# A change to a kernel

A Trainium2 kernel in Tile. Each change is traced through the code before it is run; then its result is given, and at the end why.

## The inputs

The reference program's inputs, by name, type and shape:

~~~text
r_user: int32 [16384]
r_hist: int32 [200, 16384]
r_item: int32 [16384]
r_cate: int32 [16384]
L0_rec_u_emb: float32 [100000, 64]
L0_rec_i_emb: float32 [100000, 64]
L0_rec_c_emb: float32 [1000, 64]
L0_rec_au_W1: float32 [256, 36]
L0_rec_au_b1: float32 [36]
L0_rec_au_alpha: float32 [36]
L0_rec_au_W2: float32 [36, 1]
L0_rec_au_b2: float32 [1]
L0_rec_W1: float32 [256, 80]
L0_rec_b1: float32 [80]
L0_rec_alpha1: float32 [80]
L0_rec_W2: float32 [80, 40]
L0_rec_b2: float32 [40]
L0_rec_alpha2: float32 [40]
L0_rec_W3: float32 [40, 2]
L0_rec_b3: float32 [2]
~~~

## The kernel

This version passes the check below.

~~~python
from contextlib import ExitStack
import concourse.bass as bass
import concourse.tile as tile
from concourse import mybir
from concourse.bass import ds, ts
from concourse._compat import with_exitstack
F32 = mybir.dt.float32
I32 = mybir.dt.int32
AF = mybir.ActivationFunctionType
ALU = mybir.AluOpType
PSUM = bass.MemoryType.PSUM
P = 128
D = 64
EPS = 1e-8
CH = 512
S = 32
CD = 2 * CH
LPB = 24
LAND = 12
EVERY = 4
ROW = 4 * 2 * D
U8 = mybir.dt.uint8
EARLY = 4
IDX = 2
XI = 2
@with_exitstack
def din_kernel(
    ctx: ExitStack,
    tc: tile.TileContext,
    r_user: bass.AP,
    r_hist: bass.AP,
    r_item: bass.AP,
    r_cate: bass.AP,
    u_emb: bass.AP,
    i_emb: bass.AP,
    c_emb: bass.AP,
    au_W1: bass.AP,
    au_b1: bass.AP,
    au_alpha: bass.AP,
    au_W2: bass.AP,
    au_b2: bass.AP,
    W1: bass.AP,
    b1: bass.AP,
    alpha1: bass.AP,
    W2: bass.AP,
    b2: bass.AP,
    alpha2: bass.AP,
    W3: bass.AP,
    b3: bass.AP,
    out: bass.AP,
):
    nc = tc.nc
    L, B = r_hist.shape
    NT = B // P
    TD = 2 * CD // P
    ND = NT // TD
    V = i_emb.shape[0]
    A = au_W1.shape[1]
    Z1, Z2, ZO = W1.shape[1], W2.shape[1], W3.shape[1]
    const = ctx.enter_context(tc.tile_pool(name="const", bufs=1))
    small = ctx.enter_context(tc.tile_pool(name="small", bufs=2))
    psum = ctx.enter_context(tc.tile_pool(name="psum", bufs=1, space=PSUM))
    dram = ctx.enter_context(tc.tile_pool(name="dram", bufs=1, space=bass.MemoryType.DRAM))
    def col(v):
        return v.rearrange("(p o) -> p o", o=1)
    def quarter(e, g, n=S):
        return slice((2 * e + g) * S, (2 * e + g) * S + n)
    eps = const.tile([P, 1], F32, name="eps")
    nc.vector.memset(eps, EPS)
    parts = [(0, S), (S, A - S)]
    start = ctx.enter_context(ExitStack())
    pre = start.enter_context(tc.tile_pool(name="pre", bufs=3))
    once = start.enter_context(tc.tile_pool(name="once", bufs=1))
    blk_h = once.tile([P, P], F32, name="blk_h")
    blk_i = once.tile([P, P], F32, name="blk_i")
    blk_m = const.tile([P, P], F32, name="blk_m")
    au_w = once.tile([P, 4, A], F32, name="au_w")
    au_bias = const.tile([P, 1], F32, name="au_bias")
    au_al = const.tile([P, 1], F32, name="au_al")
    au_1al = const.tile([P, 1], F32, name="au_1al")
    au_w2 = const.tile([P, 1], F32, name="au_w2")
    au_bias2 = const.tile([P, 1], F32, name="au_bias2")
    for t in (blk_h, blk_i, blk_m, au_bias, au_al, au_w2):
        nc.vector.memset(t, 0.0)
    nc.sync.dma_start(au_bias2, au_b2.partition_broadcast(P))
    for e in range(2):
        rows = au_W1.rearrange("(g d) a -> d g a", d=D)[e * S : (e + 1) * S]
        for g in range(2):
            r = quarter(e, g)
            nc.sync.dma_start(au_w[r], rows)
            for q, (a0, n) in enumerate(parts):
                c, a = quarter(q, g, n), slice(a0, a0 + n)
                nc.vector.tensor_add(blk_h[r, c], au_w[r, 0, a], au_w[r, 2, a])
                nc.vector.tensor_sub(blk_i[r, c], au_w[r, 1, a], au_w[r, 2, a])
                nc.vector.tensor_copy(blk_m[r, c], au_w[r, 3, a])
    for g in range(2):
        for q, (a0, n) in enumerate(parts):
            r, a = quarter(q, g, n), slice(a0, a0 + n)
            nc.sync.dma_start(au_bias[r], col(au_b1)[a])
            nc.sync.dma_start(au_al[r], col(au_alpha)[a])
            nc.sync.dma_start(au_w2[r], au_W2[a])
    nc.vector.tensor_scalar(au_1al, au_al, -1.0, 1.0, ALU.mult, ALU.add)
    nc.vector.tensor_mul(au_1al, au_1al, au_w2)
    nc.vector.tensor_mul(au_al, au_al, au_w2)
    itT = const.tile([P, ND, CD], F32, name="itT")
    cur = const.tile([P, NT, D], F32, name="cur")
    nc.vector.memset(cur, 0.0)
    land = [const.tile([P, TD, 2 * D], F32, name=f"land{i}") for i in range(EARLY)]
    idx = [const.tile([P, NT], I32, name=f"idx{i}") for i in range(IDX)]
    side = [const.tile([P, 2 * D], F32, name=f"side{i}") for i in range(2)]
    addr = [const.tile([1, ND // EVERY, P], I32, name=f"addr{i}") for i in range(IDX)]
    stats = [const.tile([P, 2 * ND, nc.vector.BN_STATS_DIM], F32, name=f"st{i}") for i in range(2)]
    rstds = [const.tile([P, 1], F32, name=f"rs{i}") for i in range(2)]
    shifts = [const.tile([P, 1], F32, name=f"sh{i}") for i in range(2)]
    px, pz = (psum.tile([P, CD], F32, name=n) for n in ("px", "pz"))
    ph = psum.tile([P, CD], F32, name="ph")
    pg = psum.tile([P, CD], F32, name="pg")
    table = dram.tile([V, 2 * D], F32, name="table")
    xi = dram.tile([ND, P, CD], F32, name="xi")
    ucT = dram.tile([2, ND, P, CD], F32, name="ucT")
    ZA = D
    ZB = Z1 - ZA
    J = P // (2 * ZB)
    w1a = const.tile([P, 4, P], F32, name="w1a")
    w1b = const.tile([P, 4, P + 2 * ZB * (J - 1)], F32, name="w1b")
    za, zb, z2 = (
        [const.tile([n, 1], F32, name=f"{m}{i}") for i in ("b", "al", "1al")]
        for m, n in (("za", P), ("zb", P), ("z2", 2 * Z2))
    )
    bias3 = const.tile([S, ZO], F32, name="bias3")
    mean_of = {
        n: const.tile([n * m, n * m], F32, name=f"mean{n}") for n, m in ((ZA, 2), (ZB, 2 * J), (Z2, 2))
    }
    zstats = [
        const.tile([n, m, nc.vector.BN_STATS_DIM], F32, name=f"zst{i}")
        for i, (n, m) in enumerate(((P, 2 * ND), (P, 2 * ND // J), (2 * Z2, 2 * ND)))
    ]
    zbase = dram.tile([ND + ND // J, P, CD], F32, name="zbase")
    for n, t in mean_of.items():
        m = t.shape[0] // n
        unit = once.tile([n, m, n], F32, name=f"unit{n}")
        nc.vector.memset(unit, 0.0)
        nc.gpsimd.affine_select(
            out=unit, in_=unit, compare_op=ALU.not_equal, fill=1.0, base=0,
            pattern=[[0, m], [-1, n]], channel_multiplier=1,
        )
        unit = unit.rearrange("u m v -> u (m v)")
        nc.tensor.matmul(ph[: n * m, : n * m], unit, unit, start=True, stop=True)
        nc.vector.tensor_scalar_mul(t, ph[: n * m, : n * m], 1.0 / m)
    def load_head_weights():
        for t in (w1a, w1b):
            nc.vector.memset(t, 0.0)
        for g in range(2):
            for e in range(2):
                rows = W1.rearrange("(f d) z -> d f z", d=D)[e * S : (e + 1) * S]
                nc.sync.dma_start(w1a[quarter(e, g), :, ts(g, ZA)], rows[:, :, :ZA])
                z0 = 2 * ZB * (J - 1) + ZB * g
                nc.sync.dma_start(w1b[quarter(e, g), :, z0 : z0 + ZB], rows[:, :, ZA:])
        nc.sync.dma_start(bias3, b3.partition_broadcast(S))
        for i, (v, w) in enumerate(((b1, b2), (alpha1, alpha2))):
            for g in range(2):
                nc.sync.dma_start(za[i][ts(g, ZA)], col(v)[:ZA])
                nc.sync.dma_start(z2[i][ts(g, Z2)], col(w))
            for m in range(2 * J):
                nc.sync.dma_start(zb[i][ts(m, ZB)], col(v)[ZA:])
        for t in (za, zb, z2):
            nc.vector.tensor_scalar(t[2], t[1], -1.0, 1.0, ALU.mult, ALU.add)
    def gather(dst, ids, rows):
        for n in range(ids.shape[1]):
            nc.gpsimd.indirect_dma_start(
                out=dst[:, n, :],
                out_offset=None,
                in_=rows,
                in_offset=bass.IndirectOffsetOnAxis(ap=ids[:, n : n + 1], axis=0),
            )
    def load_ids(t, ids):
        nc.sync.dma_start(t, ids.rearrange("(p n) -> p n", n=NT))
    def load_hist_ids(i, l):
        ids = r_hist[ds(l, 1), :]
        nc.sync.dma_start(idx[i], ids.rearrange("l (p n) -> p (l n)", n=NT))
        with nc.allow_non_contiguous_dma(reason="one index of each partition"):
            nc.sync.dma_start(
                addr[i], ids.rearrange("l (p c n) -> l c n p", p=P, n=EVERY * TD)[:, :, EVERY * TD - 1]
            )
    def to_addresses(i):
        nc.vector.tensor_scalar_mul(addr[i], addr[i], ROW)
    def has_side(k):
        return k % EVERY == EVERY - 1
    def by_tile(t, i):
        return t[:, ts(i, CH)].rearrange("p (n t) -> p n t", t=S)
    def transpose(dst, rows, n=TD):
        for i in range(2):
            for e in range(2):
                nc.vector.transpose(
                    by_tile(dst[ts(e, D)], i)[:, :n], rows[ts(i, D), :n, ts(e, S)]
                )
    def transpose_back(rows, src, n=TD):
        for i in range(2):
            for e in range(2):
                nc.vector.transpose(
                    rows[ts(i, D), :n, ts(e, S)], by_tile(src[ts(e, D)], i)[:, :n]
                )
    def layer(dst, pairs, n=CH, onto=False):
        for i in range(2):
            cols = slice(i * CH, i * CH + n)
            for j, (lhsT, rhs) in enumerate(pairs):
                nc.tensor.matmul(
                    dst[:, cols], lhsT, rhs[:, cols],
                    start=(j == 0 and not onto), stop=(j == len(pairs) - 1),
                    skip_group_check=onto,
                )
    def scale_and_shift(mean, var, n, rstd=None, shift=None):
        std = small.tile([P, 1], F32, tag="std", name="std")
        nc.scalar.activation(std[:n], var, AF.Sqrt, bias=eps[:n])
        if rstd is None:
            rstd = small.tile([P, 1], F32, tag="rstd", name="rstd")
            shift = small.tile([P, 1], F32, tag="shift", name="shift")
        nc.vector.reciprocal(rstd[:n], std[:n])
        nc.vector.scalar_tensor_tensor(shift[:n], mean, -1.0, rstd[:n], ALU.mult, ALU.mult)
        return rstd[:n], shift[:n]
    ids = [once.tile([P, NT], I32, name=f"ids{i}") for i in range(3)]
    for t, v in zip(ids, (r_item, r_user, r_cate)):
        load_ids(t, v)
    load_hist_ids(0, 0)
    per = V // P
    rest = V - P * per
    grid = i_emb[: P * per].rearrange("(p n) d -> p n d", n=per)
    grid_out = table[: P * per].rearrange("(p n) d -> p n d", n=per)
    blocks = [(n0, min(TD, per - n0)) for n0 in range(0, per, TD)]
    if blocks[-1][1] == TD and rest:
        blocks.append((per, 0))
    tabs = {}
    def table_rows(b):
        n0, n = blocks[b]
        tab = pre.tile([P, TD, 2 * D], F32, tag="tab", name="tab")
        m = n
        if n:
            nc.sync.dma_start(tab[:, :n, :D], grid[:, n0 : n0 + n])
        if b == len(blocks) - 1 and rest:
            nc.vector.memset(tab[:, n, :D], 0.0)
            nc.sync.dma_start(tab[:rest, n, :D], i_emb[P * per :])
            m = n + 1
        rT = pre.tile([P, CD], F32, tag="rT", name="rT")
        transpose(rT, tab, m)
        layer((px, pz)[b % 2], [(blk_h, rT)], n=m * S)
        tabs[b] = tab, m
    def table_store(b):
        n0, n = blocks[b]
        tab, m = tabs.pop(b)
        transpose_back(tab[:, :, D:], (px, pz)[b % 2], m)
        if n:
            nc.scalar.dma_start(grid_out[:, n0 : n0 + n], tab[:, :n])
        if m > n:
            nc.scalar.dma_start(table[P * per :], tab[:rest, n])
    def fetch_one(j):
        c, k = j % ND, j // ND
        gather(land[j % EARLY][:, :, :D], ids[k][:, ts(c, TD)], (i_emb, u_emb, c_emb)[k])
    def keep_one(j):
        c, k = j % ND, j // ND
        if k == 0:
            transpose(itT[:, c], land[j % EARLY])
            layer(ph, [(blk_i, itT[:, c])])
            t = pre.tile([P, CD], F32, tag="t", name="t")
            nc.scalar.activation(t, ph, AF.Identity, bias=au_bias)
            nc.scalar.dma_start(xi[c], t)
        else:
            t = pre.tile([P, CD], F32, tag="t", name="t")
            transpose(t, land[j % EARLY])
            nc.scalar.dma_start(ucT[k - 1, c], t)
    with tc.manual_schedule():
        done = 0
        for j in range(3 * ND + 1):
            if j < 3 * ND:
                fetch_one(j)
            while done < len(blocks) + 1 and done < 2 * j + 2 + j // 12:
                if done < len(blocks):
                    table_rows(done)
                if done:
                    table_store(done - 1)
                done += 1
            if j:
                keep_one(j - 1)
        while done < len(blocks) + 1:
            if done < len(blocks):
                table_rows(done)
            table_store(done - 1)
            done += 1
        load_head_weights()
    start.close()
    with ExitStack() as main:
        ring = main.enter_context(tc.tile_pool(name="ring", bufs=1))
        land += [
            ring.tile([P, TD, 2 * D], F32, name=f"land{i}") for i in range(EARLY, LAND)
        ]
        hx = [ring.tile([P, 2, CD], F32, name=f"hx{i}") for i in range(2)]
        xit = [ring.tile([P, CD], F32, name=f"xit{i}") for i in range(XI)]
        zt = ring.tile([P, 2, CD], F32, name="zt")
        for k in range(-10, 0):
            nc.vector.memset(land[k % LAND], 0.0)
        for t in hx:
            nc.vector.memset(t, 0.0)
        layer(px, [(blk_m, hx[0][:, 0])])
        nc.vector.bn_stats(stats[-1 % 2][:, 0, :], hx[0][:, 0, :CH])
        for c in range(1, 2 * ND):
            nc.vector.tensor_copy(stats[-1 % 2][:, c, :], stats[-1 % 2][:, 0, :])
        for i in range(2):
            nc.vector.memset(rstds[i], 0.0)
            nc.vector.memset(shifts[i], 0.0)
        nc.sync.dma_start(xit[-1 % XI], xi[ND - 1])
        flat = table.rearrange("v d -> (v d)").bitcast(U8)
        def rows_by_address(m, part):
            l, c = divmod(m, ND // EVERY)
            dst = side[m % 2].bitcast(U8)
            n = P // EVERY
            _, at = nc.values_load_multi_w_load_instructions(
                addr[l % IDX][:, c, ts(part, n)],
                engines=(mybir.EngineType.Activation,), min_val=0, max_val=ROW * (V - 1),
                skip_runtime_bounds_check_because="the DMA checks the address against the table",
            )
            for j, a in enumerate(at):
                p = part * n + j
                nc.scalar.dma_start(dst[p : p + 1], flat[ds(a, ROW)].rearrange("(o d) -> o d", o=1))
        def by_row(t):
            return t.rearrange("p (n d) -> p n d", d=D)
        def x_of(k):
            return land[k % LAND][:, :, D:]
        def fetch(k):
            l, c = divmod(k, ND)
            n = TD - has_side(k)
            gather(land[k % LAND][:, :n], idx[l % IDX][:, c * TD : c * TD + n], table)
            nc.sync.dma_start(xit[k % XI], xi[c])
        def turn(k):
            rows = land[k % LAND].rearrange("p n (s e c) -> p n s e c", s=2, e=2)
            for i in range(2):
                for e in range(2):
                    dst = hx[k % 2][ts(e, D), :, ts(i, CH)]
                    nc.vector.transpose(
                        dst.rearrange("p s (n t) -> p n s t", t=S), rows[ts(i, D), :, :, e]
                    )
        def product(k):
            hm = hx[k % 2][:, 0]
            nc.vector.tensor_mul(hm, ph, itT[:, k % ND])
            layer(px, [(blk_m, hm)], onto=True)
        def hidden(k):
            l, c = divmod(k, ND)
            nc.vector.tensor_add(x_of(k), by_row(px), by_row(hx[k % 2][:, 1]))
            for i in range(2):
                nc.vector.bn_stats(
                    stats[l % 2][:, 2 * c + i, :], x_of(k)[:, ts(i, TD // 2)]
                )
        def weigh(k):
            nc.vector.tensor_mul(by_row(pg), by_row(pg), x_of(k))
            yT = hx[k % 2][:, 0]
            nc.vector.transpose(yT, pg)
            r = small.tile([P, 2, TD], F32, tag="r", name="r")
            nc.vector.tensor_reduce(
                r, yT.rearrange("p (i n u) -> p i n u", i=2, u=S), mybir.AxisListType.X, ALU.add
            )
            r1 = small.tile([D, 2, TD], F32, tag="r1", name="r1")
            nc.vector.tensor_copy(r1, r[D:])
            w = ph[:, :TD]
            for i in range(2):
                nc.vector.scalar_tensor_tensor(
                    w[ts(i, D)], r[:D, i], au_bias2[:D], r1[:, i], ALU.add, ALU.add
                )
            c = k % ND
            rows = land[k % LAND][:, :, :D]
            nc.vector.tensor_mul(by_row(pg), rows, w.unsqueeze(2).to_broadcast([P, TD, D]))
            nc.vector.tensor_add(cur[:, ts(c, TD)], by_row(pg), cur[:, ts(c, TD)])
        def moments(l):
            i = l % 2
            mv = small.tile([P, 2], F32, tag="mv", name="mv")
            nc.vector.bn_aggr(mv, stats[i].rearrange("p c s -> p (c s)"))
            other = small.tile([P, 2], F32, tag="other", name="other")
            for q in range(2):
                for g in range(2):
                    nc.vector.tensor_copy(other[quarter(q, g)], mv[quarter(q, 1 - g)])
            total = small.tile([P, 2], F32, tag="total", name="total")
            nc.vector.tensor_add(total, mv, other)
            mean = small.tile([P, 1], F32, tag="mean", name="mean")
            nc.vector.tensor_scalar_mul(mean, total[:, 0:1], 0.5)
            dev = small.tile([P, 1], F32, tag="dev", name="dev")
            nc.vector.tensor_sub(dev, mv[:, 0:1], mean)
            half = small.tile([P, 1], F32, tag="half", name="half")
            nc.vector.tensor_scalar_mul(half, total[:, 1:2], 0.5)
            var = small.tile([P, 1], F32, tag="var", name="var")
            nc.vector.scalar_tensor_tensor(var, dev, dev, half, ALU.mult, ALU.add)
            scale_and_shift(mean, var, P, rstds[i], shifts[i])
        def step(k, last=None):
            def has(j):
                return last is None or j <= last
            if has(k):
                fetch(k)
            if has(k - 10):
                i = (k - 10) // ND % 2
                nc.scalar.activation(
                    by_row(pg), x_of(k - 10), AF.Sigmoid, bias=shifts[i], scale=rstds[i]
                )
                nc.scalar.activation(pg, pg, AF.Identity, bias=au_al, scale=au_1al)
            if has(k - 1):
                turn(k - 1)
                nc.scalar.copy(ph, hx[(k - 1) % 2][:, 0])
            if has(k - 2):
                hidden(k - 2)
            if has(k - 1):
                nc.scalar.copy(px, xit[(k - 1) % XI])
                product(k - 1)
            if has(k - 2) and (k - 2) % ND == ND - 1:
                moments((k - 2) // ND)
            if k % ND == 2 and has(k + ND):
                to_addresses((k // ND + 1) % IDX)
            if has(k + EVERY):
                m, part = divmod(k, EVERY)
                rows_by_address(m + 1, part)
            if has(k) and has_side(k):
                nc.scalar.copy(land[k % LAND][:, TD - 1], side[k // EVERY % 2])
            if has(k - 10):
                weigh(k - 10)
        def fetch_ids(k, l0, n):
            l, c = divmod(k, ND)
            if c == 0 and l + 1 < n:
                load_hist_ids((l + 1) % IDX, l0 + l + 1)
        def window(j):
            return slice(2 * ZB * (J - 1 - j), 2 * ZB * (J - 1 - j) + P)
        def base_of_layer1():
            for rest in (False, True):
                for c in range(ND):
                    j = c % J if rest else 0
                    last = not rest or j == J - 1
                    for i in range(2):
                        nc.sync.dma_start(zt[:, i], ucT[i, c])
                    for f, t in ((1, itT[:, c]), (0, zt[:, 0]), (2, zt[:, 1])):
                        w = w1b[:, f, window(j)] if rest else w1a[:, f]
                        for i in range(2):
                            nc.tensor.matmul(
                                pz[:, ts(i, CH)], w, t[:, ts(i, CH)],
                                start=(f == 1 and j == 0), stop=(f == 2 and last),
                            )
                            yield
                    if last:
                        nc.scalar.activation(
                            zt[:, 0], pz, AF.Identity, bias=(zb if rest else za)[0]
                        )
                        nc.sync.dma_start(zbase[ND + c // J if rest else c], zt[:, 0])
                        yield
                        yield
        to_addresses(0)
        for part in range(EVERY):
            rows_by_address(0, part)
        rest_l = L % LPB + LPB
        with tc.For_i(0, L - rest_l, LPB) as l0:
            with tc.manual_schedule():
                for k in range(LPB * ND):
                    fetch_ids(k, l0, LPB + 1)
                    step(k)
        K = rest_l * ND
        def home(i):
            t = land[(K + i // 2) % LAND].rearrange("p (s n) d -> p s (n d)", s=2)
            return t[:, i % 2]
        homes = [0, 1, 2, 3, 6, 7, 8, 9, 4, 5]
        def z_of(c):
            return home(homes[c])
        def rest_of(c):
            return home(homes[ND + c // J])
        def load_base(*cs):
            for c in cs:
                nc.sync.dma_start(z_of(c), zbase[c])
        def row_sums(i, n, m, t):
            for h in range(2):
                nc.vector.bn_stats(zstats[i][:, 2 * m + h, :], t[:n, ts(h, CH)])
        def layer1(c):
            nc.scalar.copy(px, z_of(c))
            if c % J == 0:
                nc.scalar.copy(pz, rest_of(c))
            curT = xit[c % XI]
            transpose(curT, cur[:, ts(c, TD)])
            layer(px, [(w1a[:, 3], curT)], onto=True)
            layer(pz, [(w1b[:, 3, window(c % J)], curT)], onto=True)
        def keep1(c):
            nc.scalar.copy(z_of(c), px)
            row_sums(0, P, c, z_of(c))
            if c % J == J - 1:
                nc.scalar.copy(rest_of(c), pz)
                row_sums(1, P, c // J, rest_of(c))
        def row_factors(i, unit, n):
            mean_mat = mean_of[unit]
            mv = small.tile([P, 2], F32, tag=f"zmv{i}", name="zmv")[:n]
            nc.vector.bn_aggr(mv, zstats[i].rearrange("p c s -> p (c s)"))
            mean = ph[:n, i * 8 : i * 8 + 1]
            nc.tensor.matmul(mean, mean_mat, mv[:, 0:1], start=True, stop=True)
            dev = small.tile([P, 1], F32, tag=f"zdev{i}", name="zdev")[:n]
            nc.vector.tensor_sub(dev, mv[:, 0:1], mean)
            nc.vector.scalar_tensor_tensor(dev, dev, dev, mv[:, 1:2], ALU.mult, ALU.add)
            var = ph[:n, i * 8 + 4 : i * 8 + 5]
            nc.tensor.matmul(var, mean_mat, dev, start=True, stop=True)
            rstd = small.tile([P, 1], F32, tag=f"zrstd{i}", name="zrstd")[:n]
            shift = small.tile([P, 1], F32, tag=f"zshift{i}", name="zshift")[:n]
            return scale_and_shift(mean, var, n, rstd, shift)
        def dice(dst, t, p, factors, consts):
            rstd, shift = factors
            n = t.shape[0]
            nc.scalar.activation(p[:n], t, AF.Sigmoid, bias=shift, scale=rstd)
            nc.vector.tensor_scalar(p[:n], p[:n], consts[2], consts[1], ALU.mult, ALU.add)
            nc.vector.tensor_mul(dst[:n], p[:n], t)
        w2a = zt[:, 1, : 2 * Z2]
        w2b = zt[:, 1, 2 * Z2 : 2 * Z2 * (J + 1)].rearrange("p (j z) -> p j z", j=J)
        w3 = zt[: 2 * Z2, 1, 2 * Z2 * (J + 1) :]
        def load_late_weights():
            nc.vector.memset(zt[:, 1], 0.0)
            for g in range(2):
                nc.sync.dma_start(w2a[ts(g, ZA), ts(g, Z2)], W2[:ZA])
                for j in range(J):
                    nc.sync.dma_start(w2b[ts(2 * j + g, ZB), j, ts(g, Z2)], W2[ZA:])
                o0 = (ND - 1) * 2 * ZO + ZO * g
                nc.sync.dma_start(w3[ts(g, Z2), o0 : o0 + ZO], W3)
        with tc.manual_schedule():
            work = base_of_layer1()
            for k in range(K):
                if k == K - 2 * ND:
                    load_late_weights()
                fetch_ids(k, L - rest_l, rest_l)
                step(k, last=K - 1)
                next(work, None)
            load_base(0, 1)
            for k in range(K, K + 10):
                step(k, last=K - 1)
                if k < K + 4:
                    load_base(*((2, 3), (ND, ND + 1), (4, 5), (6, 7))[k - K])
                c = k - K - 2
                if c >= 1:
                    keep1(c - 1)
                if c >= 0:
                    layer1(c)
            keep1(ND - 1)
            spare = [home(i) for i in range(18, 24)]
            fa, fb = row_factors(0, ZA, P), row_factors(1, ZB, P)
            def activated(c):
                if c % J == 0:
                    dice(rest_of(c), rest_of(c), spare[4 + c // J], fb, zb)
                a = spare[c % 4]
                dice(a, z_of(c), a, fa, za)
                layer(
                    (px, pz, pg, ph)[c % 4][: 2 * Z2], [(w2a, a), (w2b[:, c % J], rest_of(c))]
                )
            def keep2(c):
                t = home(10 + c)[: 2 * Z2]
                nc.scalar.activation(
                    t, (px, pz, pg, ph)[c % 4][: 2 * Z2], AF.Identity, bias=z2[0]
                )
                row_sums(2, 2 * Z2, c, t)
            for c in range(ND + 2):
                if c < ND:
                    activated(c)
                if c >= 2:
                    keep2(c - 2)
            f2 = row_factors(2, Z2, 2 * Z2)
            n = ND * 2 * ZO
            for c in range(ND):
                a = spare[c % 4]
                dice(a, home(10 + c)[: 2 * Z2], a, f2, z2)
                at = (ND - 1 - c) * 2 * ZO
                for i in range(2):
                    nc.tensor.matmul(
                        px[:n, ts(i, CH)], w3[:, at : at + n], a[: 2 * Z2, ts(i, CH)],
                        start=(c == 0), stop=(c == ND - 1),
                    )
            rT, res = spare[4][:S], spare[5][:S]
            nc.vector.transpose(rT, px[:S])
            rT = rT.rearrange("t (i n c g o) -> t i g c n o", i=2, n=TD, c=ND, g=2)
            for i in range(2):
                for g in range(2):
                    nc.vector.tensor_add(
                        res[:, ts(2 * i + g, NT * ZO)].rearrange("t (c n o) -> t c n o", c=ND, n=TD),
                        rT[:, i, g],
                        bias3.unsqueeze(1).unsqueeze(1).to_broadcast([S, ND, TD, ZO]),
                    )
            nc.sync.dma_start(
                out.rearrange("(q t n) o -> t q (n o)", t=S, n=NT),
                res.rearrange("t (q m) -> t q m", q=4),
            )
_INS = ["r_user", "r_hist", "r_item", "r_cate"] + [
    "L0_rec_" + n
    for n in (
        "u_emb i_emb c_emb au_W1 au_b1 au_alpha au_W2 au_b2 W1 b1 alpha1 W2 b2 alpha2 W3 b3".split()
    )
]
def kernel(**inputs):
    import numpy as np
    from concourse import bacc
    from concourse.bass_utils import run_bass_kernel_spmd
    nc = bacc.Bacc("TRN2", target_bir_lowering=False, num_devices=1)
    arrays, args = {}, []
    for name in _INS:
        a = np.ascontiguousarray(inputs[name])
        arrays[f"in_{name}"] = a
        args.append(
            nc.dram_tensor(f"in_{name}", a.shape, mybir.dt.from_np(a.dtype), kind="ExternalInput").ap()
        )
    shape = (inputs["r_user"].shape[0], inputs["L0_rec_W3"].shape[1])
    args.append(nc.dram_tensor("out_0", shape, F32, kind="ExternalOutput").ap())
    with tile.TileContext(nc) as tc:
        din_kernel(tc, *args)
    r = run_bass_kernel_spmd(nc, [arrays], core_ids=[0])
    return r.results[0]["out_0"]
~~~

## The check

Each version is built for the chip and then run in the instruction-level simulator with its race detector on. The run must end, and the outputs must be finite and agree with the reference within bounds. A version can fail by a data race, a semaphore race, a deadlock, NaN or inf, wrong values, a read of memory that it has not written, or a refusal by the build. The simulator fills memory that was never written with NaN and refuses most reads of bytes that still belong to an earlier tile. Tile gives a tile its slot at its first write; tiles of one tag take their slots in the order in which the code first writes them, while other ready work may be reordered; a deadlock over slots is found when the kernel is built.

## Change 1, to the kernel above

~~~diff
--- before.py
+++ after.py
@@ -17,7 +17,8 @@
 CD = 2 * CH
 LPB = 24
 LAND = 12
-EVERY = 4
+SIDES = ((8, 7), (16, 11))
+EARLIER = 0
 ROW = 4 * 2 * D
 U8 = mybir.dt.uint8
 EARLY = 4
@@ -107,8 +108,8 @@
     nc.vector.memset(cur, 0.0)
     land = [const.tile([P, TD, 2 * D], F32, name=f"land{i}") for i in range(EARLY)]
     idx = [const.tile([P, NT], I32, name=f"idx{i}") for i in range(IDX)]
-    side = [const.tile([P, 2 * D], F32, name=f"side{i}") for i in range(2)]
-    addr = [const.tile([1, ND // EVERY, P], I32, name=f"addr{i}") for i in range(IDX)]
+    side = [[const.tile([P, 2 * D], F32, name=f"side{q}{i}") for i in range(2)] for q in range(2)]
+    addr = [[const.tile([1, P], I32, name=f"addr{q}{i}") for i in range(2)] for q in range(2)]
     stats = [const.tile([P, 2 * ND, nc.vector.BN_STATS_DIM], F32, name=f"st{i}") for i in range(2)]
     rstds = [const.tile([P, 1], F32, name=f"rs{i}") for i in range(2)]
     shifts = [const.tile([P, 1], F32, name=f"sh{i}") for i in range(2)]
@@ -131,10 +132,6 @@
     mean_of = {
         n: const.tile([n * m, n * m], F32, name=f"mean{n}") for n, m in ((ZA, 2), (ZB, 2 * J), (Z2, 2))
     }
-    zstats = [
-        const.tile([n, m, nc.vector.BN_STATS_DIM], F32, name=f"zst{i}")
-        for i, (n, m) in enumerate(((P, 2 * ND), (P, 2 * ND // J), (2 * Z2, 2 * ND)))
-    ]
     zbase = dram.tile([ND + ND // J, P, CD], F32, name="zbase")
     for n, t in mean_of.items():
         m = t.shape[0] // n
@@ -176,16 +173,19 @@
     def load_ids(t, ids):
         nc.sync.dma_start(t, ids.rearrange("(p n) -> p n", n=NT))
     def load_hist_ids(i, l):
-        ids = r_hist[ds(l, 1), :]
-        nc.sync.dma_start(idx[i], ids.rearrange("l (p n) -> p (l n)", n=NT))
+        nc.sync.dma_start(idx[i], r_hist[ds(l, 1), :].rearrange("l (p n) -> p (l n)", n=NT))
+    def load_addresses(q, m, l):
+        n = SIDES[q][1] % ND * TD + TD - 1
+        ids = r_hist[ds(l, 1), :].rearrange("l (p n) -> l n p", n=NT)[:, n : n + 1]
         with nc.allow_non_contiguous_dma(reason="one index of each partition"):
-            nc.sync.dma_start(
-                addr[i], ids.rearrange("l (p c n) -> l c n p", p=P, n=EVERY * TD)[:, :, EVERY * TD - 1]
-            )
-    def to_addresses(i):
-        nc.vector.tensor_scalar_mul(addr[i], addr[i], ROW)
-    def has_side(k):
-        return k % EVERY == EVERY - 1
+            nc.sync.dma_start(addr[q][m % 2].unsqueeze(1), ids)
+    def to_addresses(q, m):
+        nc.vector.tensor_scalar_mul(addr[q][m % 2], addr[q][m % 2], ROW)
+    def side_of(k):
+        for q, (every, at) in enumerate(SIDES):
+            if k % every == at:
+                return q, k // every
+        return None
     def by_tile(t, i):
         return t[:, ts(i, CH)].rearrange("p (n t) -> p n t", t=S)
     def transpose(dst, rows, n=TD):
@@ -308,27 +308,27 @@
             nc.vector.memset(shifts[i], 0.0)
         nc.sync.dma_start(xit[-1 % XI], xi[ND - 1])
         flat = table.rearrange("v d -> (v d)").bitcast(U8)
-        def rows_by_address(m, part):
-            l, c = divmod(m, ND // EVERY)
-            dst = side[m % 2].bitcast(U8)
-            n = P // EVERY
+        queues = ((nc.scalar, mybir.EngineType.Activation), (nc.sync, mybir.EngineType.SP))
+        def rows_by_address(q, m, part):
+            dst = side[q][m % 2].bitcast(U8)
+            n = P // SIDES[q][0]
+            engine, kind = queues[q]
             _, at = nc.values_load_multi_w_load_instructions(
-                addr[l % IDX][:, c, ts(part, n)],
-                engines=(mybir.EngineType.Activation,), min_val=0, max_val=ROW * (V - 1),
+                addr[q][m % 2][:, ts(part, n)],
+                engines=(kind,), min_val=0, max_val=ROW * (V - 1),
                 skip_runtime_bounds_check_because="the DMA checks the address against the table",
             )
             for j, a in enumerate(at):
                 p = part * n + j
-                nc.scalar.dma_start(dst[p : p + 1], flat[ds(a, ROW)].rearrange("(o d) -> o d", o=1))
+                engine.dma_start(dst[p : p + 1], flat[ds(a, ROW)].rearrange("(o d) -> o d", o=1))
         def by_row(t):
             return t.rearrange("p (n d) -> p n d", d=D)
         def x_of(k):
             return land[k % LAND][:, :, D:]
         def fetch(k):
             l, c = divmod(k, ND)
-            n = TD - has_side(k)
+            n = TD - (side_of(k) is not None)
             gather(land[k % LAND][:, :n], idx[l % IDX][:, c * TD : c * TD + n], table)
-            nc.sync.dma_start(xit[k % XI], xi[c])
         def turn(k):
             rows = land[k % LAND].rearrange("p n (s e c) -> p n s e c", s=2, e=2)
             for i in range(2):
@@ -407,19 +407,31 @@
                 product(k - 1)
             if has(k - 2) and (k - 2) % ND == ND - 1:
                 moments((k - 2) // ND)
-            if k % ND == 2 and has(k + ND):
-                to_addresses((k // ND + 1) % IDX)
-            if has(k + EVERY):
-                m, part = divmod(k, EVERY)
-                rows_by_address(m + 1, part)
-            if has(k) and has_side(k):
-                nc.scalar.copy(land[k % LAND][:, TD - 1], side[k // EVERY % 2])
+            if has(k):
+                if side_of(k):
+                    q, m = side_of(k)
+                    nc.scalar.copy(land[k % LAND][:, TD - 1], side[q][m % 2])
+                for q in (1, 0):
+                    every, at = SIDES[q]
+                    m, part = divmod(k + every + EARLIER - at - 1, every)
+                    if has(m * every + at):
+                        rows_by_address(q, m, part)
+                nc.sync.dma_start(xit[k % XI], xi[k % ND])
             if has(k - 10):
                 weigh(k - 10)
         def fetch_ids(k, l0, n):
             l, c = divmod(k, ND)
             if c == 0 and l + 1 < n:
                 load_hist_ids((l + 1) % IDX, l0 + l + 1)
+            for q, (every, at) in enumerate(SIDES):
+                for ahead, make in ((6, True), (4, False)):
+                    m, part = divmod(k + every + EARLIER - at - 1 + ahead, every)
+                    row = (m * every + at) // ND
+                    if part == 0 and row < n:
+                        if make:
+                            load_addresses(q, m, l0 + row)
+                        else:
+                            to_addresses(q, m)
         def window(j):
             return slice(2 * ZB * (J - 1 - j), 2 * ZB * (J - 1 - j) + P)
         def base_of_layer1():
@@ -444,14 +456,19 @@
                         nc.sync.dma_start(zbase[ND + c // J if rest else c], zt[:, 0])
                         yield
                         yield
-        to_addresses(0)
-        for part in range(EVERY):
-            rows_by_address(0, part)
+        for q, (every, at) in enumerate(SIDES):
+            done = divmod(every + EARLIER - at - 1, every)
+            for m in range(done[0] + 1):
+                load_addresses(q, m, (m * every + at) // ND)
+                to_addresses(q, m)
+            for m in range(done[0] + 1):
+                for part in range(every if m < done[0] else done[1]):
+                    rows_by_address(q, m, part)
         rest_l = L % LPB + LPB
         with tc.For_i(0, L - rest_l, LPB) as l0:
             with tc.manual_schedule():
                 for k in range(LPB * ND):
-                    fetch_ids(k, l0, LPB + 1)
+                    fetch_ids(k, l0, LPB + 4)
                     step(k)
         K = rest_l * ND
         def home(i):
@@ -505,6 +522,11 @@
         w2a = zt[:, 1, : 2 * Z2]
         w2b = zt[:, 1, 2 * Z2 : 2 * Z2 * (J + 1)].rearrange("p (j z) -> p j z", j=J)
         w3 = zt[: 2 * Z2, 1, 2 * Z2 * (J + 1) :]
+        zstats, n = [], 0
+        for rows, m in ((P, 2 * ND), (P, 2 * ND // J), (2 * Z2, 2 * ND)):
+            w = m * nc.vector.BN_STATS_DIM
+            zstats.append(zt[:rows, 0, n : n + w].rearrange("p (c s) -> p c s", c=m))
+            n += w
         def load_late_weights():
             nc.vector.memset(zt[:, 1], 0.0)
             for g in range(2):
~~~

### Trace

1. The diff, hunk by hunk.
- Constants: `EVERY` becomes `SIDES = ((8, 7), (16, 11))` and `EARLIER = 0`.
- Const tiles: `side` becomes 2x2 tiles [128,128] F32; `addr` becomes 2x2 tiles [1,128] I32.
- The const `zstats` tiles go.
- `load_hist_ids` loses its address load; `load_addresses`, `to_addresses(q, m)` and `side_of` are new.
- `rows_by_address` takes q, and q=1 issues on SP.
- `fetch` loses its `xit` load.
- `step` has the side copy first, then the row loads, then the `xit` load.
- `fetch_ids` issues address loads and conversions.
- The prologue before the loop and the bound `LPB + 4` change.
- `zstats` becomes views of `zt[:, 0]`.

2. Sizes. `TD = 2*1024/128 = 16`. `homes` has ten entries and must hold `ND + ND//J`. ND=8 and J=4 fit, so NT=128, ZB=16, Z1=80. For q=0 the column is 7*16+15 = 127, the last of tile 7. For q=1 it is 11%8*16+15 = 63, the last of tile 3. These are the columns `fetch` leaves out, since `n = TD - 1` when `side_of(k)` is not None. `side_of(7)` is (0,0), `side_of(11)` is (1,0), `side_of(15)` is (0,1), `side_of(27)` is (1,1). A returned tuple is truthy even when it is (0,0), so `if side_of(k)` does not skip it.

3. Shapes of the address load. `r_hist[ds(l,1), :]` rearranged to [1,128,128] and cut at `n : n + 1` is [1,1,128]; `addr[q][m % 2].unsqueeze(1)` is [1,1,128]. They match. `rows_by_address` reads `[:, ts(part, n)]` with n=16 for q=0 and n=8 for q=1, so 8 and 16 parts cover 128 addresses exactly.

4. When are addresses ready? In `fetch_ids` for q=0, the index is k+0+6 for the load: at k=2 it gives m=1, part 0, and `addr[0][1]` is loaded. At k=4 it is multiplied by ROW. Part 0 of m=1 is read at k=8. For q=1 the base is k+16-11-1 = k+4, so the load of m=1 is at k=6, the conversion at k=8 and the first read at k=12. The m=0 addresses come from the prologue. Nothing reads an address tile before its write.

5. Loop boundary. At LPB=24 there are 192 steps. For q=0 the prologue `done` is divmod(0,8) = (0,0): addresses of m=0, no rows. The body loads m=24 at k=186, with row (192+7)//8 = 24, parity 0 like m=0 of the next trip. For q=1 `done` is (0,4): parts 0 to 3 of m=0. The body at k=188 to 191 issues parts 0 to 3 of m=12, parity 0, from row 25. The next trip's k=0 gives part 4 of m=0. The phase matches, and row l0+25 lies inside L because at least 24 rows follow the loop.

6. Does every part of a side tile arrive before the copy that reads it? The read in `step` is `nc.scalar.copy(land[k % LAND][:, TD - 1], side[q][m % 2])`. The rows follow it: `m, part = divmod(k + every + EARLIER - at - 1, every)`. For q=0 this is divmod(k, 8):
- prologue: no part of m=0;
- k=0: part 0, partitions 0 to 15;
- k=6: part 6, partitions 96 to 111;
- k=7: the copy of all 128 partitions of `side[0][0]` comes first, then part 7, partitions 112 to 127.
So at the first copy, partitions 112 to 127 have not been loaded by any earlier line.

7. Is there another writer for those 16 partitions? `side` is made in the const pool, and no memset names it. The list of memsets holds `land`, `hx`, `rstds`, `shifts`, `cur`, the weight tiles and a few others, none of them `side`. The unpatched code ran `rows_by_address(m + 1, part)` a whole group ahead and filled group 0 in the prologue; that lead is what is gone. Reordering by the scheduler does not help: dependencies follow program order, so the part 7 DMA is a later write that must wait for the copy as a WAR.

8. The same for q=1. divmod(k+4, 16) at k=11 is (0,15). The copy of `side[1][0]` at k=11 precedes part 15, partitions 120 to 127. At k=15 q=0 copies `side[0][1]` with part 7 of m=1 still to come. From m=2 on, the missing partitions would hold rows of two groups earlier, which would be wrong values. The k=7 read is earlier than all of these.

9. Moved `xit` load. At step k, `nc.scalar.copy(px, xit[(k - 1) % XI])` reads the other buffer, and the load of `xit[k % 2]` comes later in the same step for use at k+1. `xit[-1 % XI]` is preloaded for k=0. When `has(k)` fails no load is made, and the last use is at step K with buffer K-1. This closes.

10. `zstats` in `zt[:, 0]`. The widths are 16, 4 and 16 records; at six F32 each this is 216 of 1024 elements. `base_of_layer1` yields 96+20 = 116 times and K is at least 192, so its use of `zt[:, 0]` ends before `keep1`. `w2a`, `w2b` and `w3` lie in `zt[:, 1]`. Space grows by about 1 KiB of `side` and shrinks by 864 bytes of `zstats`.

11. Weighing. Address timing, loop phase, `xit` and `zstats` hold. The side copy does not: on every schedule the step k=7 copy reads 16 partitions of a tile that nothing ever wrote there, in the first trip of the loop. The simulator has NaN in those bytes, and the Activation copy reads them directly. The forecast is a failure by a read of memory never written, with NaN carried on as the near alternative and stale rows behind it.

Verdict before the run: it reads memory that it has not written, or goes out of bounds (chance of passing: 4 in 100).

### Result

The version read memory that it had not written, or went out of bounds.

~~~text
RuntimeError: Attempt to read data for sbuf tensor side00_142 (id: 24) accessed memory that's partially uninitialized
~~~

## Trying a fix

Step 6 found it: `side00_142` (id 24) is `side[0][0]`, partly uninitialized because part 7 follows the k=7 copy. `EARLIER = 0` set it off, and step 8's q=1 shares it. One shared step of lead completes both tiles first and keeps the copy ahead of the row loads.

~~~diff
--- before.py
+++ after.py
@@ -19,5 +19,5 @@
 LAND = 12
 SIDES = ((8, 7), (16, 11))
-EARLIER = 0
+EARLIER = 1
 ROW = 4 * 2 * D
 U8 = mybir.dt.uint8
~~~

Part 7 of q=0 now goes out at k=6 and part 15 of q=1 at k=10, before the copies at k=7 and k=11. The prologue grows to one part and five parts, and each trip ends handing over exactly those. Address conversions still lead by four steps, and rows reach only l0+25. No tile is added. What remains is a fault after k=7 that the first stop hid, such as in the SP row loads or the moved `zstats`; passing is likely. Chance of passing: 86 in 100.

The patched version passed the check.

The pass confirms that part 7 at k=6 and part 15 at k=10 complete both side tiles before their copies; it does not prove the moved `xit` load or the `zstats` views each alone, and the patched version was not run on a chip. The patch cures the fault and gives up only the zero lead of `EARLIER`. Issuing the rows above the copy in `step` would mend it too, but puts that issue ahead of the copy.

## Why change 1 failed

The rule is Tile's: it tracks dependencies in program order, so a DMA written later cannot feed an earlier read in the same trip of the loop. Before the change, `rows_by_address(m + 1, part)` ran a whole group ahead and the prologue filled group 0, which kept every part before its copy.

A chip would be harmed (not run): the first copies take undefined bytes, and from m=2 on each group takes its last part from two groups earlier.

The trace in hindsight. Step 6 decided it, by listing the parts against the copy at k=7; step 7 excluded another writer and step 8 found the same fault for q=1, which the patched version removes too. Step 2 inferred ND=8 and J=4 from `homes`, and step 10 took six values per record, which no printed line gives. The pass supports steps 4, 5, 9 and 10 in the simulator, since the moved `xit` load and the `zstats` views stay and the address schedule only shifts by one step.

To carry over. When a prefetch spread over steps is given a new lead, list which part each step issues and check that the last part is written in program order before the consumer, including the order of the two inside one step and what the prologue fills.
